# Gated delta-rule attention block with short convolution and gated MLP

A Trainium2 kernel in raw Bass, and a series of changes to it. Each change is traced through the code, then its result is given.

The kernel works through tiles of 128 tokens for two batch rows, and `run` gives every engine one `step` that finishes tile t while it starts tile n, with a Fori loop over the middle tiles. PE does projections, transposes and the chunked delta-rule matmuls (four chunks of 32 tokens) into the eight banks of `PS`; ACT moves PSUM to SBUF and evaluates Exp, Ln, Silu and Square; DVE does the convolution, products, reductions and state updates; Pool expands the gates and solves the triangular systems; SP moves data through DRAM scratch. Buffers such as `sq`, `osq`, `kbq`, `kbT`, `qtT`, `gx` and `so` are reused in every tile. Each `Signal` is a semaphore with a fixed count per tile, and `at(tile, k)` turns that into an absolute value to wait for. Data accesses are ordered by semaphore counts, on one engine as well as between engines.

## The inputs

The reference program's inputs, by name, type and shape:

~~~text
L0_attn_x: float32 [2, 4096, 512]
L0_attn_qk_w: float32 [512, 512]
L0_attn_vg_w: float32 [1024, 512]
L0_attn_o_w: float32 [512, 512]
L0_attn_a_w: float32 [16, 512]
L0_attn_b_w: float32 [16, 512]
L0_attn_b_bias: float32 [16]
L0_attn_beta_bias: float32 [16]
L0_attn_A_log: float32 [16]
L0_attn_dt_bias: float32 [16]
L0_attn_q_conv_w: float32 [256, 1, 4]
L0_attn_k_conv_w: float32 [256, 1, 4]
L0_attn_v_conv_w: float32 [512, 1, 4]
L0_ffn_gate_up_packed: int32 [2816, 64]
L0_ffn_gate_up_scales: float16 [4, 2816]
L0_ffn_down_packed: int32 [512, 176]
L0_ffn_down_scales: float16 [11, 512]
~~~

## The kernel

This version passes the check below. Parts that the changes do not touch are left out, as marked.

~~~python
from contextlib import ExitStack
from itertools import chain
import numpy as np
import concourse.bass as bass
from concourse import mybir
F32 = mybir.dt.float32
F16 = mybir.dt.float16
BF16 = mybir.dt.bfloat16
F32R = mybir.dt.float32r
F8 = mybir.dt.float8e4
I32 = mybir.dt.int32
ALU = mybir.AluOpType
ACT = mybir.ActivationFunctionType
AX = mybir.AxisListType
P = 128
NB = 2
C = 512
KB = C // P
H, DK, DV = 16, 16, 32
HG = 8
NHALF = H // HG
CH = 32
NR = 4
PV = 2 * DV
NC = P // CH
FI = 1408
FM = FI // P
NQKV = 8
TAPS = 4
G_FLOOR = -200.0
NU = 2 * FM
U_PAIRED = 0
EXP = "exp_and_others"
LOG = "natural_log"
SILU = "silu_and_others"
GW = 2 * FI // 4
DW = C // 4
F8_UNIT = 64.0
MAG_BITS = 0x1C1C1C1C
SIGN_BITS = -0x7F7F7F80
class Signal:
    def __init__(self, sem, per):
        self.sem, self.per = sem, per
    def at(self, tile, k):
        if tile is None:
            return self.sem, k
        if isinstance(tile.base, int):
            return self.sem, (tile.base + tile.off) * self.per + k
        return self.sem, tile.base * self.per + (tile.off * self.per + k)
class Tile:
    def __init__(self, base, off, first=False):
        self.base, self.off, self.first = base, off, first
    @property
    def number(self):
        return self.base + self.off
    def next(self):
        return Tile(self.base, self.off + 1)
    def before(self):
        return Tile(self.base, self.off - 1)
def bc(ap, n):
    return ap.unsqueeze(len(ap.shape)).broadcast_to(list(ap.shape) + [n])
def build(nc, A, out):
    NIT = A["x"].shape[1] // P
    scr_a = nc.dram_tensor("scr_a", (NB, NC, CH, H, CH), F32).ap()
    scr_t = nc.dram_tensor("scr_t", (NB, NC, H, CH, CH), F32).ap()
    with ExitStack() as ctx:
        def sb(name, shape, dt=F32):
            return ctx.enter_context(nc.sbuf_tensor(name, shape, dt))
        def signal(name, per):
            return Signal(ctx.enter_context(nc.semaphore("s_" + name)), per)
# ... lines 71 to 104 left out
        R = sb("R", [P, NB, H, DV + DK])
# ... lines 106 to 121 left out
        E = gm
# ... lines 123 to 125 left out
        D = arena[:, 6144:7168].rearrange("p (b h i) -> p b h i", b=NB, h=H)
# ... lines 127 to 129 left out
        Y = sb("Y", [P, NB, H * DK])
        YT = sb("YT", [P, NB, NHALF, P])
        S = sb("S", [P, NC, NB, NHALF, PV])
# ... lines 133 to 157 left out
        PS = ctx.enter_context(nc.psum_tensor("PS", [P, 8, 512], F32))
# ... lines 159 to 174 left out
        cin_done = signal("cin_done", 8)
        tap0_done = signal("tap0_done", 8)
        y_copied = signal("y_copied", 2)
        u_copied = signal("u_copied", 8)
        yt_copied = signal("yt_copied", 1)
        ee_done = signal("ee_done", 1)
        lnz_done = signal("lnz_done", 1)
        ex_done = signal("ex_done", 1)
        silu_done = signal("silu_done", 5)
        fa_scaled = signal("fa_scaled", NU)
        sg_done = signal("sg_done", FM)
        osq_done = signal("osq_done", 2)
        o_copied = signal("o_copied", 2)
        ro_done = signal("ro_done", 2)
        decay_done = signal("decay_done", 2)
        qksq_done = signal("qksq_done", 2)
        qk_kept = signal("qk_kept", 2)
        ot_copied = signal("ot_copied", 2)
        rr_done = signal("rr_done", 2)
        v_copied = signal("v_copied", 2)
        gs_done = signal("gs_done", 2)
        knq_copied = signal("knq_copied", 4)
        kbq_copied = signal("kbq_copied", 4)
        rst_done = signal("rst_done", 2)
        ysq_done = signal("ysq_done", 2)
# ... lines 200 to 207 left out
        ku_masked = signal("ku_masked", 8)
        state_part = signal("state_part", 8)
        state_done = signal("state_done", 8)
        g_part = signal("g_part", 2)
        beta_part = signal("beta_part", 3)
        g_done = signal("g_done", 1)
        halo_out = signal("halo_out", 1)
        fa_second = signal("fa_second", NU)
        fa_third = signal("fa_third", NU)
        fa_done = signal("fa_done", NU)
        h_done = signal("h_done", FM)
        so_done = signal("so_done", 2)
        o_scaled = signal("o_scaled", 2)
        o_gated = signal("o_gated", 2)
        ss_done = signal("ss_done", 2)
        coef_done = signal("coef_done", 6)
        qk_part = signal("qk_part", 4)
        qk_done = signal("qk_done", 2)
        rk_done = signal("rk_done", 2)
        kt_done = signal("kt_done", 2)
        attn_added = signal("attn_added", 2)
        stats_part = signal("stats_part", 2)
        mean_part = signal("mean_part", 1)
        mean_done = signal("mean_done", 1)
        a_done = signal("a_done", 2)
# ... lines 233 to 274 left out
        def hold(eng, sem, value):
            eng.wait_ge(sem, value)
            eng.sem_inc(carrier.sem, 1)
        def paired(w, b):
            o = (w * NB + b) * NHALF * PV
            return PS[:, 0:NR, o:o + NHALF * PV].rearrange("p r (f n) -> p f r n", f=NHALF)
        def by_pair(ap):
            return ap.rearrange("p (f r n) -> p f r n", f=NHALF, r=NR)
# ... lines 283 to 293 left out
        def bank(u, fill):
            return (2 if u % 2 and u > U_PAIRED else 4) + fill
        def unit_before(u):
            return u - 1 if u <= U_PAIRED else u - 2
        def x_rows(c, r):
            return PS[c * CH:(c + 1) * CH, r, :].rearrange("p (k o d) -> p k o d", k=4, d=DK)
        block = ctx.enter_context(nc.Block())
        def run(eng, step):
            step(eng, None, Tile(0, 0, first=True), True)
            with nc.Fori(0, NIT - 2, engines=[eng.engine], hint_back_edge=True) as it:
                step(eng, Tile(it, 0), Tile(it, 1), True)
            step(eng, Tile(NIT - 2, 0), Tile(NIT - 1, 0), False)
            step(eng, Tile(NIT - 1, 0), None, False)
        def sp_step(eng, t, n, more):
# ... lines 308 to 312 left out
            if n:
                for b in range(NB):
                    hold(eng, *a_done.at(n, b + 1))
                    eng.dma_start(scr_a[b].rearrange("c j h i -> (c j) (h i)"), kbq[:, b, :]).then_inc(a_written.sem, 16)
                    hold(eng, *a_written.at(n, 16 * (b + 1)))
                    for c in range(NC):
# ... lines 319 to 331 left out
            eng.dma_start(scr_t[:, :, :, :, :].rearrange("b c h j i -> (b c h) (j i)"),
                          arena[:, 1024:2048]).then_inc(t_written.sem, 16)
            hold(eng, *t_written.at(n, 16))
            for b in range(NB):
# ... lines 336 to 349 left out
                             (sc16[:, :, :], A["gus"])):
                eng.dma_start(dst, src).then_inc(consts_loaded.sem, 16)
            eng.dma_start(dns, A["dns"].unsqueeze(0).broadcast_to([P, FM, C])).then_inc(dns_loaded.sem, 16)
            run(eng, sp_step)
        def split_x(eng, n):
            hold(eng, *xt_copied.at(n, NB))
            if not n.first:
                hold(eng, *gu_out.at(n.before(), 2 * NU))
            eng.tensor_copy(xh[:, :, :], xnT[:, :, :]).then_inc(xh_done.sem, 1)
            hold(eng, *xh_done.at(n, 1))
            eng.tensor_tensor(xl[:, :, :], xnT[:, :, :], xh[:, :, :].bitcast(F32), ALU.subtract).then_inc(xl_done.sem, 1)
        def masked_g(eng, t, n):
            if t:
                hold(eng, *p_done.at(t, NB))
            for b in range(NB):
                eng.tensor_tensor(gm[:, b, :, :], g[:, b, :].unsqueeze(2).broadcast_to([P, H, CH]),
                                  tri[:, :].unsqueeze(1).broadcast_to([P, H, CH]), ALU.mult).then_inc(gm_done.sem, 1)
        def expanded_g(eng, t, n):
            hold(eng, *g_done.at(n, 1))
            if t:
                hold(eng, *sums_out.at(t, 1))
            for b in range(NB):
                eng.tensor_copy(gx[:, b, :].rearrange("p (h d) -> p h d", d=DK),
                                g[:, b, :].unsqueeze(2).broadcast_to([P, H, DK])).then_inc(gx_done.sem, 1)
        def next_tile(eng, t, n):
            hold(eng, *ex_done.at(n, 1))
            if t:
                hold(eng, *state_done.at(t, NB * NC))
            eng.tensor_copy(exs[:, :, :], ex[:, :, 2 * H:]).then_inc(exs_moved.sem, 1)
            hold(eng, *gs_done.at(n, NB))
            if t:
                hold(eng, *o_gated.at(t, NB))
            eng.tensor_copy(gs[:, :, :], gsn[:, :, :]).then_inc(gs_moved.sem, 1)
        def solve(eng, n):
            if not n.first:
# ... lines 385 to 392 left out
            for j in range(CH - 1):
# ... lines 394 to 397 left out
                eng.tensor_tensor(pr, la[:, j, j + 1:].unsqueeze(1).broadcast_to([P, w, r]), bc(lt[:, 0:w, j], r),
                                  ALU.mult).then_inc(solve_part.sem, 1)
                eng.wait_ge(*solve_part.at(n, 2 * j + 1))
                tail = lt[:, 0:w, j + 1:]
                eng.tensor_tensor(tail, tail, pr, ALU.subtract).then_inc((t_done if j == CH - 2 else solve_part).sem, 1)
        def pool_step(eng, t, n, more):
            if n:
                split_x(eng, n)
# ... lines 406 to 410 left out
        def _(eng):
# ... lines 412 to 415 left out
            for m in range(FM):
                eng.wait_ge(f8_done.sem, KB + m // 5 + 1)
                eng.tensor_tensor(wdn[:, m, :], dnp8[:, m, :], dns[:, m, :], ALU.mult).then_inc(wdn_done.sem, 1)
            eng.wait_ge(consts_loaded.sem, 16 * 13)
            run(eng, pool_step)
        def log_variance(eng, m):
            eng.wait_ge(*mean_done.at(m, 1))
            eng.activation(rst[:, :], mv[:, :, 1], ACT.Ln, bias=eps[:, 1:2]).then_inc(rst_done.sem, 1)
        def layer_norm_scale(eng, m):
            eng.wait_ge(*rst_done.at(m, 1))
            eng.activation(rst[:, :], rst[:, :], ACT.Exp, scale=-0.5).then_inc(rst_done.sem, 1)
        def x_transposed(eng, m, before):
            for b in range(NB):
# ... lines 429 to 432 left out
                eng.activation(xnT[:, :, b * P:(b + 1) * P], PS[:, 6 + b, :].rearrange("p (k t) -> p k t", k=KB),
                               ACT.Copy).then_inc(xt_copied.sem, 1)
        def act_step(eng, t, n, more):
            def project(m):
# ... lines 437 to 441 left out
                eng.activation(cin[:, m, :, TAPS - 1:], PS[:, 5 - m % 2, 0:NB * P].rearrange("p (b t) -> p b t", b=NB),
                               ACT.Copy).then_inc(cin_done.sem, 1)
                eng.wait_ge(*cin_done.at(n, m + 1))
                if m == 0:
# ... lines 446 to 450 left out
            def unit(u):
# ... lines 452 to 455 left out
                if u >= 4:
                    eng.wait_ge(*(h_done if u % 2 else sg_done).at(n, m - 1))
                elif not n.first:
                    eng.wait_ge(*(h_done if u % 2 else sg_done).at(n.before(), FM))
                eng.activation(fa[:, u % 4, :], PS[:, bank(u, 0), 0:NB * P], ACT.Copy,
                               scale=sc[:, u % 2, KB * m:KB * m + 1]).then_inc(fa_scaled.sem, 1)
            def gate(m):
                if not n:
                    return
                eng.wait_ge(*fa_done.at(n, 2 * m + 1))
                if m >= 2:
                    eng.wait_ge(*h_done.at(n, m - 1))
                elif not n.first:
                    eng.wait_ge(*h_done.at(n.before(), FM))
                eng.activation(sg[:, m % 2, :], fa[:, 2 * m % 4, :], ACT.Silu).then_inc(sg_done.sem, 1)
            def u_rows(c):
                if not t:
                    return
                s = slice(c * CH, (c + 1) * CH)
                eng.wait_ge(*ys_out.at(t, c + 1))
                for b in range(NB):
                    eng.activation(ub[s, b, :].rearrange("p (r z n) -> p r z n", r=NR, z=2),
                                   PS[s, 0:NR, 0:C // 2].rearrange("p r (z q n) -> p r z q n", z=2, q=NB)[:, :, :, b, :],
                                   ACT.Copy).then_inc(u_copied.sem, 1)
            def qk_silu(m):
                if not n:
                    return
                eng.wait_ge(*taps_done.at(n, m + 1))
                eng.activation(qkv[:, m, :], qkv[:, m, :], ACT.Silu).then_inc(silu_done.sem, 1)
            def qk_squares(b):
                if not n:
                    return
                eng.wait_ge(*qk_turned.at(n, b + 1))
                if n.first and b == 0:
                    eng.wait_ge(wgu_by_act.sem, 2)
                    eng.wait_ge(wgu_by_pool.sem, 2)
                    eng.wait_ge(wdn_done.sem, FM)
                eng.activation(sqk[:, b, :], PS[:, 6 - 2 * b, :], ACT.Square).then_inc(qksq_done.sem, 1)
            def gate_silu(b):
                if not n:
                    return
                eng.wait_ge(*gate_out.at(n, b + 1))
                if t and b == 0:
                    eng.wait_ge(*gs_moved.at(t, 1))
                eng.activation(gsn[:, b, :], PS[:, 5 - b, :], ACT.Silu).then_inc(gs_done.sem, 1)
            def masked_keys(b):
                eng.wait_ge(*kqn_turned.at(n, b + 1))
                if b:
                    eng.wait_ge(*gram_out.at(n, b))
                for e in range(2):
                    eng.activation(knq[:, :, e, :, :], PS[:, 6, :].rearrange("p (w f t) -> p f w t", w=2, f=NHALF),
                                   ACT.Copy, scale=par[:, e:e + 1]).then_inc(knq_copied.sem, 1)
            def other_keys(b):
                eng.wait_ge(*kbq_turned.at(n, b + 1))
                eng.activation(kbT[:, :, :].rearrange("p f t -> p (f t)"), PS[:, 7, 0:NHALF * P],
                               ACT.Copy).then_inc(kbq_copied.sem, 1)
                if t:
                    eng.wait_ge(*qs_out.at(t, NC))
                eng.activation(qtT[:, b, :, :].rearrange("p f t -> p (f t)"), PS[:, 7, NHALF * P:2 * NHALF * P],
                               ACT.Copy).then_inc(kbq_copied.sem, 1)
            def y_rows():
                if not t:
                    return
                eng.wait_ge(*x_out.at(t, 1))
                for b in range(NB):
                    eng.activation(Y[:, b, :].rearrange("p (f r n) -> p r f n", f=NHALF, r=NR),
                                   PS[:, 0:NR, C // 2:3 * C // 4].rearrange("p r (q f n) -> p r q f n", q=NB,
                                                                           f=NHALF)[:, :, b, :, :],
                                   ACT.Copy).then_inc(y_copied.sem, 1)
            def y_columns():
                if not t:
                    return
                eng.wait_ge(*y_turned.at(t, 1))
                eng.activation(YT[:, :, :, :].rearrange("p b f t -> p (b f t)"), PS[:, 7, :], ACT.Copy,
                               scale=-1.0).then_inc(yt_copied.sem, 1)
            def decay(b):
                if not n:
                    return
                eng.wait_ge(*decay_out.at(n, b + 1))
                eng.activation(E[:, b, :, :].rearrange("p h i -> p (h i)"), PS[:, 5 - b, :],
                               ACT.Exp).then_inc(decay_done.sem, 1)
# ... lines 537 to 573 left out
            project(6)
            u_rows(1)
            project(7)
            u_rows(2)
            decay(0)
            u_rows(3)
            decay(1)
            if n:
                masked_keys(0)
            if t:
                eng.wait_ge(*pu_out.at(t, 1))
                for b in range(NB):
                    eng.activation(by_pair(sq[:, b, :]), paired(1, b), ACT.Copy).then_inc(o_copied.sem, 1)
            if n:
                other_keys(0)
            if t:
                for b in range(NB):
                    eng.wait_ge(*o_copied.at(t, b + 1))
                    eng.activation(osq[:, b, :], sq[:, b, :], ACT.Square).then_inc(osq_done.sem, 1)
            eng.preload_act_table_set(LOG)
            if more:
                log_variance(eng, n.next())
            if t:
                eng.wait_ge(*so_done.at(t, NB))
                eng.activation(ro[:, :, :], so[:, :, :], ACT.Ln, bias=eps[:, 2:3], scale=1.0 / DV).then_inc(ro_done.sem, 1)
            eng.preload_act_table_set(EXP)
            if t:
                eng.wait_ge(*ro_done.at(t, 1))
                eng.activation(ro[:, :, :], ro[:, :, :], ACT.Exp, scale=-0.5).then_inc(ro_done.sem, 1)
            if more:
                layer_norm_scale(eng, n.next())
            if n:
                masked_keys(1)
                other_keys(1)
            eng.preload_act_table_set(SILU)
            if n:
                gate_silu(0)
                gate_silu(1)
                eng.wait_ge(*taps_done.at(n, NQKV))
                eng.activation(qkv[:, 4:NQKV, :], qkv[:, 4:NQKV, :], ACT.Silu).then_inc(silu_done.sem, 1)
            if t:
                for b in range(NB):
                    eng.wait_ge(*o_turned.at(t, b + 1))
                    eng.activation(oT[b].rearrange("p k t -> p (k t)"), PS[:, 6 + b, :],
                                   ACT.Copy).then_inc(ot_copied.sem, 1)
            unit(0)
            if not n:
                return
            for b in range(NB):
                eng.wait_ge(*v_turned.at(n, b + 1))
                eng.activation(R[:, b, :, 0:DV], PS[:, b, :].rearrange("p (h v) -> p h v", h=H),
                               ACT.Copy).then_inc(v_copied.sem, 1)
            for m in range(FM):
                if m:
# ... lines 628 to 634 left out
            for i, b in enumerate((1, 0)):
# ... lines 636 to 638 left out
                eng.activation(knq[:, :, :, :, :].rearrange("p f e w t -> p (f e w t)")[:, 0:C], PS[:, b, :],
                               ACT.Square, accum_out=ys[:, b:b + 1]).then_inc(ysq_done.sem, 1)
            eng.wait_ge(*ysq_done.at(n, NB))
            eng.activation(yr[:, :], ys[:, :], ACT.Ln, bias=eps[:, 0:1], scale=1.0 / C).then_inc(yr_done.sem, 1)
# ... lines 643 to 666 left out
        def layer_norm_stats(eng, m):
            eng.wait_ge(*x_loaded.at(m, 16 * NB))
            for b in range(NB):
                eng.bn_stats(st[:, b, :], xt[:, b, :]).then_inc(stats_part.sem, 1)
            hold(eng, *stats_part.at(m, NB))
            eng.bn_aggr(mv[:, 0, :], st[:, 0, :]).then_inc(mean_part.sem, 1)
            eng.bn_aggr(mv[:, 1, :], st[:, 1, :]).then_inc(mean_done.sem, 1)
        def layer_norm_apply(eng, m):
            eng.wait_ge(*rst_done.at(m, 2))
            for b in range(NB):
                eng.tensor_scalar(xt[:, b, :], xt[:, b, :], mv[:, b, 0:1], rst[:, b:b + 1], ALU.subtract,
                                  ALU.mult).then_inc(xn_done.sem, 1)
# ... lines 679 to 689 left out
        def dve_step(eng, t, n, more):
            def conv(m):
                if not n:
                    return
                for k in range(1, TAPS):
                    for mm in (m, m + 1):
                        if k == 1:
                            eng.wait_ge(*tap0_done.at(n, mm + 1))
                        elif mm == m:
                            eng.wait_ge(*taps_part.at(n, 2 * m + 2 * (k - 1)))
                        acc = qkv[:, mm, :].rearrange("p (b t) -> p b t", b=NB)
                        eng.scalar_tensor_tensor(out=acc, in0=cin[:, mm, :, k:k + P], scalar=cw[:, mm, k:k + 1], in1=acc,
                                                 op0=ALU.mult, op1=ALU.add).then_inc(
                            (taps_done if k == TAPS - 1 else taps_part).sem, 1)
            def unit(u):
# ... lines 705 to 708 left out
                for k in range(1, KB):
# ... lines 710 to 714 left out
                    eng.scalar_tensor_tensor(out=fa[:, u % 4, :], in0=PS[:, bank(u, k // 2), k % 2 * NB * P:][:, 0:NB * P],
                                             scalar=sc[:, u % 2, KB * m + k:KB * m + k + 1], in1=fa[:, u % 4, :],
                                             op0=ALU.mult, op1=ALU.add).then_inc(
                        (fa_second, fa_third, fa_done)[k - 1].sem, 1)
            def hidden(m):
# ... lines 720 to 723 left out
                if m == 0:
                    eng.wait_ge(*halo_out.at(n, 1))
                eng.tensor_tensor(inner[:, m, :], fa[:, (2 * m + 1) % 4, :], sg[:, m % 2, :], ALU.mult).then_inc(h_done.sem, 1)
            def state(c):
                if not t:
                    return
                for b in range(NB):
                    i = NB * c + b + 1
                    eng.wait_ge(*ku_out.at(t, c + 1))
                    if c + b == 0:
                        eng.wait_ge(*exs_moved.at(t, 1))
                    eng.tensor_tensor(tmp[:, :, :], PS[:, 7, b * NHALF * PV:(b + 1) * NHALF * PV].rearrange("p (f n) -> p f n", f=NHALF),
                                      bdmask[:, :].unsqueeze(1).broadcast_to([P, NHALF, PV]),
                                      ALU.mult).then_inc(ku_masked.sem, 1)
                    eng.wait_ge(*ku_masked.at(t, i))
                    for f in range(NHALF):
                        k = f * NC + c
                        eng.scalar_tensor_tensor(out=S[:, (c + 1) % NC, b, f, :], in0=S[:, c, b, f, :],
                                                 scalar=exs[:, b, k:k + 1], in1=tmp[:, f, :], op0=ALU.mult,
                                                 op1=ALU.add).then_inc(
                            (state_done if f == NHALF - 1 else state_part).sem, 1)
                    eng.wait_ge(*state_done.at(t, i))
            def gated(b):
                eng.wait_ge(*osq_done.at(t, b + 1))
                eng.tensor_tensor(sq[:, b, :], sq[:, b, :], gs[:, b, :], ALU.mult).then_inc(o_gated.sem, 1)
            def result(b):
                eng.wait_ge(*wo_out.at(t, b + 1))
                eng.tensor_tensor(obuf[:, b, :], obuf[:, b, :], PS[:, 6 + b, :], ALU.add).then_inc(attn_added.sem, 1)
            def keep_rows(b):
                if not n:
                    return
                eng.wait_ge(*qk_turned.at(n, b + 1))
                eng.wait_ge(*qksq_done.at(n, b + 1))
                if t and b == 0:
                    eng.wait_ge(*t_written.at(t, 16))
                eng.tensor_copy(qk_rows[:, b, :], PS[:, 6 - 2 * b, :]).then_inc(qk_kept.sem, 1)
            def sums_of_squares(b):
                if not n:
                    return
                eng.wait_ge(*qksq_done.at(n, b + 1))
                eng.tensor_reduce(ss[:, b, :], sqk[:, b, :].rearrange("p (h d) -> p h d", d=DK), AX.X,
                                  ALU.add).then_inc(ss_done.sem, 1)
            def coefficients():
                if not n:
                    return
                eng.wait_ge(*rr_done.at(n, 2))
                eng.tensor_scalar(cn[:, :, 0:H], rr[:, :, 0:H], float(DK) ** -0.5, None, ALU.mult).then_inc(coef_done.sem, 1)
                eng.tensor_copy(cn[:, :, H:], rr[:, :, H:]).then_inc(coef_done.sem, 1)
                eng.tensor_tensor(ckb[:, :, :], rr[:, :, H:], bet[:, :, :], ALU.mult).then_inc(coef_done.sem, 1)
                eng.wait_ge(*ex_done.at(n, 1))
                eng.tensor_tensor(ckg[:, :, :], rr[:, :, H:], ex[:, :, 0:H], ALU.mult).then_inc(coef_done.sem, 1)
                eng.wait_ge(*coef_done.at(n, 3))
                eng.tensor_tensor(cqg[:, :, :], cn[:, :, 0:H], ex[:, :, 0:H], ALU.mult).then_inc(coef_done.sem, 1)
                eng.tensor_tensor(ckt[:, :, :], ckb[:, :, :], ex[:, :, H:2 * H], ALU.mult).then_inc(coef_done.sem, 1)
            def put(dst, src, coef):
                return eng.tensor_tensor(dst, src, bc(coef, DK), ALU.mult)
            def rows(b):
                return qk_rows[:, b, :].rearrange("p (h d) -> p h d", d=DK)
            def products(b):
                if not n:
                    return
                eng.wait_ge(*qk_kept.at(n, b + 1))
                if t and b == 0:
                    eng.wait_ge(*a_written.at(t, 16 * NB))
                if b == 0:
                    eng.wait_ge(*coef_done.at(n, 5))
                put(kqn[:, b, :].rearrange("p (h d) -> p h d", d=DK), rows(b), cn[:, b, :]).then_inc(qk_part.sem, 1)
                put(kbq[:, b, 0:C // 2].rearrange("p (h d) -> p h d", d=DK), rows(b)[:, H:, :],
                    ckb[:, b, :]).then_inc(qk_part.sem, 1)
                put(kbq[:, b, C // 2:].rearrange("p (h d) -> p h d", d=DK), rows(b)[:, 0:H, :],
                    cqg[:, b, :]).then_inc(qk_done.sem, 1)
            def keys_for_R(b):
                if not n:
                    return
                if t and b == 0:
                    eng.wait_ge(*x_out.at(t, 1))
                put(R[:, b, :, DV:], rows(b)[:, H:, :], ckg[:, b, :]).then_inc(rk_done.sem, 1)
            def keys_for_state():
                if not n:
# ... lines 803 to 807 left out
            def gram_products(b):
                if not n:
                    return
                eng.wait_ge(*gram_out.at(n, b + 1))
                eng.wait_ge(*decay_done.at(n, b + 1))
                eng.wait_ge(*kbq_turned.at(n, b + 1))
                def heads(ap):
                    return ap.rearrange("p (f g e i) -> p g f (e i)", f=NHALF, g=4, e=2)
                Gq = PS[:, 0:4, 0:4 * CH].rearrange("p g (f n) -> p g f n", f=NHALF)
                Gk = PS[:, 0:4, 4 * CH:8 * CH].rearrange("p g (f n) -> p g f n", f=NHALF)
                Eb = E[:, b, :, :].rearrange("p h i -> p (h i)")
                eng.tensor_tensor(heads(kbq[:, b, :]), Gk, heads(Eb), ALU.mult).then_inc(a_done.sem, 1)
                eng.tensor_tensor(heads(D[:, b, :, :].rearrange("p h i -> p (h i)")), Gq, heads(Eb),
                                  ALU.mult).then_inc(p_done.sem, 1)
            if n:
                if not n.first:
# ... lines 824 to 826 left out
                eng.tensor_tensor(z[:, :, :], PS[:, 6, 0:NB * 2 * H].rearrange("p (b n) -> p b n", b=NB),
                                  biasS[:, :].unsqueeze(1).broadcast_to([P, NB, 2 * H]), ALU.add).then_inc(z_done.sem, 1)
                eng.wait_ge(*z_done.at(n, 1))
                eng.tensor_scalar(zz[:, :, :], z[:, :, :], -1.0, None, ALU.mult).then_inc(zneg_done.sem, 1)
                eng.wait_ge(*zneg_done.at(n, 1))
                eng.tensor_tensor(zz[:, :, 0:H], z[:, :, 0:H], zz[:, :, 0:H], ALU.min).then_inc(zabs_done.sem, 1)
            conv(0)
            if n:
                eng.wait_ge(*lnz_done.at(n, 1))
                eng.scalar_tensor_tensor(out=g[:, :, :], in0=z[:, :, 0:H], scalar=0.0, in1=lnz[:, :, :], op0=ALU.max,
                                         op1=ALU.add).then_inc(g_part.sem, 1)
                eng.tensor_scalar(bet[:, :, :], ee[:, :, H:], 1.0, None, ALU.add).then_inc(beta_part.sem, 1)
                eng.wait_ge(*g_part.at(n, 1))
                eng.tensor_tensor(g[:, :, :], g[:, :, :], negA[:, :].unsqueeze(1).broadcast_to([P, NB, H]),
                                  ALU.mult).then_inc(g_part.sem, 1)
                eng.wait_ge(*beta_part.at(n, 1))
                eng.reciprocal(bet[:, :, :], bet[:, :, :]).then_inc(beta_part.sem, 1)
                eng.wait_ge(*g_part.at(n, 2))
                eng.tensor_scalar(g[:, :, :], g[:, :, :], G_FLOOR, None, ALU.max).then_inc(g_done.sem, 1)
                eng.wait_ge(*beta_part.at(n, 2))
                eng.tensor_scalar(bet[:, :, :], bet[:, :, :], 2.0, None, ALU.mult).then_inc(beta_part.sem, 1)
            conv(2)
            keep_rows(0)
            sums_of_squares(0)
            conv(4)
            keep_rows(1)
            sums_of_squares(1)
            state(0)
            coefficients()
            products(0)
            state(1)
            products(1)
            if n and more:
                layer_norm_stats(eng, n.next())
            state(2)
            conv(6)
            if n:
                eng.tensor_copy(halo[:, :, :, :], cin[:, :, :, P:]).then_inc(halo_out.sem, 1)
            state(3)
            if t:
                for b in range(NB):
                    eng.wait_ge(*osq_done.at(t, b + 1))
                    eng.tensor_reduce(so[:, b, :], osq[:, b, :].rearrange("p (h v) -> p h v", v=DV), AX.X,
                                      ALU.add).then_inc(so_done.sem, 1)
                eng.wait_ge(*gs_moved.at(t, 1))
                gated(0)
                gated(1)
            gram_products(0)
            if t:
                eng.wait_ge(*ro_done.at(t, 2))
                eng.wait_ge(*o_gated.at(t, NB))
                for b in range(NB):
                    oh = sq[:, b, :].rearrange("p (h v) -> p h v", v=DV)
                    eng.tensor_tensor(oh, oh, bc(ro[:, b, :], DV), ALU.mult).then_inc(o_scaled.sem, 1)
            keys_for_R(0)
            keys_for_R(1)
            keys_for_state()
            gram_products(1)
            if n and more:
                layer_norm_apply(eng, n.next())
# ... lines 887 to 897 left out
            for i, b in enumerate((1, 0)):
                if i == 0:
                    eng.wait_ge(*yr_done.at(n, 2))
                eng.scalar_tensor_tensor(out=obuf[:, b, :], in0=PS[:, b, :], scalar=yr[:, b:b + 1],
                                         in1=obuf[:, b, :], op0=ALU.mult, op1=ALU.add).then_inc(out_done.sem, 1)
        @block.vector
        def _(eng):
# ... lines 905 to 911 left out
            eng.tensor_copy(identb[:, :], ident[:, :]).then_inc(consts_done.sem, 1)
            eng.tensor_tensor(biasS[:, :], bias[:, 0, :], bias[:, 1, :], ALU.add).then_inc(consts_done.sem, 1)
            eng.wait_ge(consts_done.sem, 2)
            eng.tensor_scalar(negm[:, :], tri[:, :], 1.0, 30000.0, ALU.subtract, ALU.mult).then_inc(consts_done.sem, 1)
            eng.wait_ge(alog_exp.sem, 1)
            eng.tensor_scalar(negA[:, :], negA[:, :], -1.0, None, ALU.mult).then_inc(consts_done.sem, 1)
            eng.tensor_scalar(sc[:, 0, :], sc16[:, 0, :], F8_UNIT, None, ALU.mult).then_inc(consts_done.sem, 1)
            eng.tensor_scalar(sc[:, 1, :], sc16[:, 1, :], F8_UNIT * F8_UNIT, None, ALU.mult).then_inc(consts_done.sem, 1)
            layer_norm_apply(eng, first)
            eng.wait_ge(gup_loaded.sem, 32)
# ... lines 922 to 935 left out
        def pe_step(eng, t, n, more):
# ... lines 937 to 972 left out
            def unit(u):
                half_unit(u, 0)
                half_unit(u, 1)
# ... lines 976 to 1033 left out
            def gate(b, kb):
                if not n:
                    return
                if kb == 0:
                    eng.wait_ge(*decay_done.at(n, b + 1))
                    if n.first and b == 0:
                        eng.wait_ge(wg_loaded.sem, 16)
                        eng.wait_ge(wo_loaded.sem, 16)
                ins = eng.matmul(PS[:, 5 - b, :], xnT[:, kb, b * P:(b + 1) * P], wg[:, kb, :], start=(kb == 0),
                                 stop=(kb == KB - 1))
                if kb == KB - 1:
                    ins.then_inc(gate_out.sem, 1)
# ... lines 1046 to 1062 left out
            def k_times_u(c):
                if not t:
                    return
                s = slice(c * CH, (c + 1) * CH)
                if c == 0:
                    hold(eng, *kt_done.at(t, NB))
                for b in range(NB):
                    hold(eng, *u_copied.at(t, NB * c + b + 1))
                    for f in range(NHALF):
                        for r in range(NR):
                            o = (b * NHALF + f) * PV
                            ins = eng.matmul(PS[r * 32:(r + 1) * 32, 7, o:o + PV],
                                             kt[s, b, f * P + r * 32:f * P + (r + 1) * 32],
                                             u[b][s, r, :, f, :, :].rearrange("p z e l -> p e z l"), start=True,
                                             stop=True, skip_group_check=True)
                ins.then_inc(ku_out.sem, 1)
            def q_times_s(c):
                if not t:
                    return
                s = slice(c * CH, (c + 1) * CH)
                for b in range(NB):
                    for f in range(NHALF):
                        for r in range(NR):
                            q = slice(r * 32, (r + 1) * 32)
                            ins = eng.matmul(paired(1, b)[s, f, r, :], qtT[q, b, f, s], S[q, c, b, f, :],
                                             start=(b + f == 0), stop=False, skip_group_check=True)
                ins.then_inc(qs_out.sem, 1)
            def p_times_u(c):
                if not t:
                    return
                s = slice(c * CH, (c + 1) * CH)
                hold(eng, *qs_out.at(t, c + 1))
                for b in range(NB):
                    for h in range(H):
                        f, r, e = h // HG, h % HG // 2, h % 2
                        ins = eng.matmul(paired(1, b)[s, f, r, e * DV:(e + 1) * DV], D[s, b, h, :],
                                         u[b][s, r, :, f, e, :], start=False, stop=True, skip_group_check=True)
                if c == NC - 1:
                    ins.then_inc(pu_out.sem, 1)
            def turn_kqn(b):
                if not n:
                    return
                eng.wait_ge(*qk_done.at(n, b + 1))
                if b:
                    eng.wait_ge(*knq_copied.at(n, 2 * b))
                else:
                    eng.wait_ge(*ex_done.at(n, 1))
                for m in range(4):
                    ins = eng.transpose(PS[:, 6, m * P:(m + 1) * P], kqn[:, b, m * P:(m + 1) * P], ident[:, :])
                ins.then_inc(kqn_turned.sem, 1)
            def turn_kbq(b):
                if not n:
                    return
                if b:
                    eng.wait_ge(*kbq_copied.at(n, 2 * b))
                else:
                    eng.wait_ge(*qk_done.at(n, 1))
                    if t:
                        eng.wait_ge(*ku_masked.at(t, NB * NC))
                for m in range(4):
                    ins = eng.transpose(PS[:, 7, m * P:(m + 1) * P], kbq[:, b, m * P:(m + 1) * P], ident[:, :])
                ins.then_inc(kbq_turned.sem, 1)
            def gram(b):
                if not n:
                    return
                hold(eng, *knq_copied.at(n, 2 * (b + 1)))
                hold(eng, *kbq_copied.at(n, 2 * (b + 1)))
                if b:
                    hold(eng, *p_done.at(n, b))
                elif t:
                    hold(eng, *o_copied.at(t, NB))
                for f in range(NHALF):
                    for c in range(NC):
                        s = slice(c * CH, (c + 1) * CH)
                        for q in range(4):
                            r = slice(q * 32, (q + 1) * 32)
                            o = PS[s, q, 0:8 * CH].rearrange("p (w n i) -> p n w i", w=2, i=CH)[:, 2 * f:2 * f + 2, :, :]
                            ins = eng.matmul(o, kbT[r, f, s], knq[r, f, :, :, s], start=True, stop=True,
                                             skip_group_check=True)
                ins.then_inc(gram_out.sem, 1)
            def turn_o():
                if not t:
                    return
                for b in range(NB):
                    eng.wait_ge(*o_scaled.at(t, b + 1))
                    if n and b == 0:
                        eng.wait_ge(*knq_copied.at(n, 2 * NB))
                        eng.wait_ge(*kbq_copied.at(n, 2 * NB))
                    for m in range(KB):
                        ins = eng.transpose(PS[:, 6 + b, m * P:(m + 1) * P], sq[:, b, m * P:(m + 1) * P], ident[:, :])
                    ins.then_inc(o_turned.sem, 1)
# ... lines 1154 to 1185 left out
            if t:
                eng.wait_ge(*y_copied.at(t, NB))
                for b in range(NB):
                    for f in range(NHALF):
                        o = (b * NHALF + f) * P
                        ins = eng.transpose(PS[:, 7, o:o + P], Y[:, b, f * P:(f + 1) * P], ident[:, :])
                ins.then_inc(y_turned.sem, 1)
            decay_sums()
            y_times_s(0)
            project(6)
            k_times_u(0)
            q_times_s(0)
            y_times_s(1)
            project(7)
            k_times_u(1)
            q_times_s(1)
            p_times_u(0)
            y_times_s(2)
            log_decay(0)
            k_times_u(2)
            q_times_s(2)
            p_times_u(1)
            y_times_s(3)
            log_decay(1)
            turn_kqn(0)
            k_times_u(3)
            q_times_s(3)
            p_times_u(2)
            gate(0, 0)
            gate(0, 1)
            p_times_u(3)
            turn_kbq(0)
            gate(0, 2)
            gate(0, 3)
            gram(0)
            gate(1, 0)
            turn_kqn(1)
            turn_kbq(1)
            gate(1, 1)
            gate(1, 2)
            gate(1, 3)
            gram(1)
            turn_o()
            if not n:
                for b in range(NB):
                    to_wo(b, 0)
                    to_wo(b, 1)
                return
            unit(0)
            eng.wait_ge(*p_done.at(n, NB))
            for b in range(NB):
                eng.wait_ge(*silu_done.at(n, NC + 1))
                for m in range(4):
                    ins = eng.transpose(PS[:, b, m * P:(m + 1) * P], qkv[:, 4 + m, b * P:(b + 1) * P], ident[:, :])
# ... lines 1240 to 1257 left out
        def _(eng):
            eng.wait_ge(consts_loaded.sem, 16 * 13)
            eng.wait_ge(zeroed.sem, 5)
            eng.wait_ge(consts_done.sem, 4)
            transpose_x(eng, Tile(0, 0, first=True), None)
            run(eng, pe_step)
# ... lines 1264 to 1278 left out
def _byte_rows(packed):
    b = np.ascontiguousarray(packed).view(np.uint8)
    return np.ascontiguousarray(b.T).view(np.int32)
# ... lines 1282 to 1302 left out
def _program(nc, arrays):
    A = {k: nc.dram_tensor("in_" + k, v.shape, mybir.dt.from_np(v.dtype), kind="ExternalInput").ap()
         for k, v in arrays.items()}
    out = nc.dram_tensor("out", arrays["x"].shape, F32, kind="ExternalOutput").ap()
    build(nc, A, out)
# ... lines 1308 to 1317 left out
~~~

## The check

Each version is built for the chip and then run in the instruction-level simulator with its race detector on. The run must end, and the outputs must be finite and agree with the reference within bounds. A version can fail by a data race (a PSUM bank conflict among them), a semaphore race, a deadlock, NaN or inf, wrong values, a read of memory that it has not written, or a refusal by the build. The simulator fills memory that was never written with NaN and refuses most reads of bytes that still belong to an earlier tile.

## Change 1, to the kernel above

~~~diff
--- before.py
+++ after.py
@@ -184,7 +184,6 @@
         fa_scaled = signal("fa_scaled", NU)
         sg_done = signal("sg_done", FM)
         osq_done = signal("osq_done", 2)
-        o_copied = signal("o_copied", 2)
         ro_done = signal("ro_done", 2)
         decay_done = signal("decay_done", 2)
         qksq_done = signal("qksq_done", 2)
@@ -217,6 +216,7 @@
         fa_done = signal("fa_done", NU)
         h_done = signal("h_done", FM)
         so_done = signal("so_done", 2)
+        o_part = signal("o_part", 2)
         o_scaled = signal("o_scaled", 2)
         o_gated = signal("o_gated", 2)
         ss_done = signal("ss_done", 2)
@@ -583,13 +583,9 @@
             if t:
                 eng.wait_ge(*pu_out.at(t, 1))
                 for b in range(NB):
-                    eng.activation(by_pair(sq[:, b, :]), paired(1, b), ACT.Copy).then_inc(o_copied.sem, 1)
+                    eng.activation(by_pair(osq[:, b, :]), paired(1, b), ACT.Square).then_inc(osq_done.sem, 1)
             if n:
                 other_keys(0)
-            if t:
-                for b in range(NB):
-                    eng.wait_ge(*o_copied.at(t, b + 1))
-                    eng.activation(osq[:, b, :], sq[:, b, :], ACT.Square).then_inc(osq_done.sem, 1)
             eng.preload_act_table_set(LOG)
             if more:
                 log_variance(eng, n.next())
@@ -602,11 +598,10 @@
                 eng.activation(ro[:, :, :], ro[:, :, :], ACT.Exp, scale=-0.5).then_inc(ro_done.sem, 1)
             if more:
                 layer_norm_scale(eng, n.next())
+            eng.preload_act_table_set(SILU)
             if n:
                 masked_keys(1)
                 other_keys(1)
-            eng.preload_act_table_set(SILU)
-            if n:
                 gate_silu(0)
                 gate_silu(1)
                 eng.wait_ge(*taps_done.at(n, NQKV))
@@ -744,8 +739,11 @@
                             (state_done if f == NHALF - 1 else state_part).sem, 1)
                     eng.wait_ge(*state_done.at(t, i))
             def gated(b):
-                eng.wait_ge(*osq_done.at(t, b + 1))
-                eng.tensor_tensor(sq[:, b, :], sq[:, b, :], gs[:, b, :], ALU.mult).then_inc(o_gated.sem, 1)
+                for f in range(NHALF):
+                    hs = slice(f * HG * DV, (f + 1) * HG * DV)
+                    eng.tensor_tensor(sq[:, b, hs].rearrange("p (r n) -> p r n", r=NR), paired(1, b)[:, f, :, :],
+                                      gs[:, b, hs].rearrange("p (r n) -> p r n", r=NR), ALU.mult).then_inc(
+                        (o_gated if f == NHALF - 1 else o_part).sem, 1)
             def result(b):
                 eng.wait_ge(*wo_out.at(t, b + 1))
                 eng.tensor_tensor(obuf[:, b, :], obuf[:, b, :], PS[:, 6 + b, :], ALU.add).then_inc(attn_added.sem, 1)
@@ -864,13 +862,14 @@
                 eng.tensor_copy(halo[:, :, :, :], cin[:, :, :, P:]).then_inc(halo_out.sem, 1)
             state(3)
             if t:
-                for b in range(NB):
-                    eng.wait_ge(*osq_done.at(t, b + 1))
-                    eng.tensor_reduce(so[:, b, :], osq[:, b, :].rearrange("p (h v) -> p h v", v=DV), AX.X,
-                                      ALU.add).then_inc(so_done.sem, 1)
+                eng.wait_ge(*pu_out.at(t, 1))
                 eng.wait_ge(*gs_moved.at(t, 1))
                 gated(0)
                 gated(1)
+                eng.wait_ge(*osq_done.at(t, NB))
+                for b in range(NB):
+                    eng.tensor_reduce(so[:, b, :], osq[:, b, :].rearrange("p (h v) -> p h v", v=DV), AX.X,
+                                      ALU.add).then_inc(so_done.sem, 1)
             gram_products(0)
             if t:
                 eng.wait_ge(*ro_done.at(t, 2))
@@ -1130,7 +1129,8 @@
                 if b:
                     hold(eng, *p_done.at(n, b))
                 elif t:
-                    hold(eng, *o_copied.at(t, NB))
+                    hold(eng, *o_gated.at(t, NB))
+                    hold(eng, *osq_done.at(t, NB))
                 for f in range(NHALF):
                     for c in range(NC):
                         s = slice(c * CH, (c + 1) * CH)
@@ -1211,20 +1211,18 @@
             k_times_u(3)
             q_times_s(3)
             p_times_u(2)
-            gate(0, 0)
-            gate(0, 1)
             p_times_u(3)
             turn_kbq(0)
-            gate(0, 2)
-            gate(0, 3)
+            for kb in range(KB):
+                gate(0, kb)
             gram(0)
             gate(1, 0)
             turn_kqn(1)
             turn_kbq(1)
             gate(1, 1)
             gate(1, 2)
+            gram(1)
             gate(1, 3)
-            gram(1)
             turn_o()
             if not n:
                 for b in range(NB):
~~~

The change drops the ACT copy of paired(1, b) into sq: ACT squares PSUM into osq, DVE's gated multiplies PSUM by gs into sq, and the SILU preload, gates and gram(1) are reordered. Two things are to be checked: whether both engines' reads of paired(1, b) are safe together and end before gram(0) writes those banks, and whether gram(0)'s holds on o_gated and osq_done can always be met.

`paired(1, b)` is `PS[:, 0:NR, o:o + NHALF * PV]` with o = (2 + b) * 128: columns 256–383 for b = 0 and 384–511 for b = 1, in banks 0 to 3, on all partitions. ACT squares both after `pu_out.at(t, 1)`. DVE's gated(0) and gated(1) read the same banks after `pu_out.at(t, 1)` and `gs_moved.at(t, 1)`; the wait on osq_done now stands behind them. Pool raised gs_moved for tile t in the step before, so it counts none of these squares. One PE signal releases both engines and neither waits for the other.

The Trainium skill's PSUM page forbids two engines in one bank and 32-partition quadrant at the same time, reads against reads and disjoint columns included. DVE's first gated read and ACT's Square therefore conflict on bank 0.

gram(0)'s holds on `o_gated.at(t, NB)` and `osq_done.at(t, NB)` rest on p_times_u(3) and k_times_u(3), both earlier in PE's queue. They keep PE's writes behind both readers, but they do not order ACT against DVE.

Verdict: it fails with a data race.

Result: the version failed with a data race.

~~~text
PsumBankConflict: PSUM bank conflict (core 0): DVE READ(PS) and the earlier Activation READ(PS) both use PSUM bank 0, partitions 0-31, and nothing orders them: the earlier instruction is Activation instruction #142 and engine DVE is only synchronized with Activation instructions through #137. Two engines may not access one 2048-byte PSUM bank within the same 32-partition quadrant at the same time, reads included and whether or not their bytes overlap (here partitions 0-127 on Activation and 0-127 on DVE): the bank is one single-ported RAM per partition and the hardware does not arbitrate. On trn2 the NEFF runs to completion and NRT reports TRAINIUM_NC_ERROR_TYPE_PSUM_COLLISION (NRT_EXEC_COMPLETED_WITH_ERR, code 1004), a colliding read can return corrupted data and a colliding Activation or DVE write is mostly dropped; measured for every pairing of a PE write, an Activation read or write and a DVE read or write in one block, clean across quadrants and across banks. Order the two with a semaphore wait, or put them on different banks. (neuron-cc's scheduler fences such pairs, in a pass concourse does not run; Tile serializes the accesses to each PSUM bank.)
[cut]
~~~

## Change 2, to the kernel above

~~~diff
--- before.py
+++ after.py
@@ -602,6 +602,7 @@
                 eng.activation(ro[:, :, :], ro[:, :, :], ACT.Exp, scale=-0.5).then_inc(ro_done.sem, 1)
             if more:
                 layer_norm_scale(eng, n.next())
+            eng.preload_act_table_set(SILU)
             if n:
                 masked_keys(1)
                 other_keys(1)
~~~

The change adds a preload of the SILU table set on ACT after layer_norm_scale, before masked_keys(1) and other_keys(1), and keeps the later preload. Two things are to be checked: whether every activation between the two preloads uses a function the SILU set holds, and whether all Exp work on ro and rst is issued before the first of them.

Between the new `eng.preload_act_table_set(SILU)` and the old one stand only masked_keys(1) and other_keys(1). masked_keys(1) issues two activations into knq, one for each e, and other_keys(1) issues one into kbT and one into qtT. All four are `ACT.Copy`. The Trainium skill's page on activation LUTs says that copy is a filler function present in every table set, so these four give the same bytes with the SILU set active. The old preload then names a set that is already in place, and gate_silu finds Silu in it.

The Exp on ro, `eng.activation(ro[:, :, :], ro[:, :, :], ACT.Exp, scale=-0.5)`, and the Exp on rst inside layer_norm_scale are both issued above the new line. ACT's queue is strict FIFO and a table load is one of its own instructions, so neither Exp can meet the SILU set.

The added line carries no wait and no then_inc. knq_copied and kbq_copied still rise by 4 in each tile, and no wait changes its value or the activation it guards.

Verdict: it passes the check.

Result: the version passed the check.

## Change 3, to the kernel above

~~~diff
--- before.py
+++ after.py
@@ -359,13 +359,13 @@
             hold(eng, *xh_done.at(n, 1))
             eng.tensor_tensor(xl[:, :, :], xnT[:, :, :], xh[:, :, :].bitcast(F32), ALU.subtract).then_inc(xl_done.sem, 1)
         def masked_g(eng, t, n):
+            hold(eng, *g_done.at(n, 1))
             if t:
                 hold(eng, *p_done.at(t, NB))
             for b in range(NB):
                 eng.tensor_tensor(gm[:, b, :, :], g[:, b, :].unsqueeze(2).broadcast_to([P, H, CH]),
                                   tri[:, :].unsqueeze(1).broadcast_to([P, H, CH]), ALU.mult).then_inc(gm_done.sem, 1)
         def expanded_g(eng, t, n):
-            hold(eng, *g_done.at(n, 1))
             if t:
                 hold(eng, *sums_out.at(t, 1))
             for b in range(NB):
@@ -474,7 +474,7 @@
                 s = slice(c * CH, (c + 1) * CH)
                 eng.wait_ge(*ys_out.at(t, c + 1))
                 for b in range(NB):
-                    eng.activation(ub[s, b, :].rearrange("p (r z n) -> p r z n", r=NR, z=2),
+                    eng.activation(kbq[s, b, :].rearrange("p (r z n) -> p r z n", r=NR, z=2),
                                    PS[s, 0:NR, 0:C // 2].rearrange("p r (z q n) -> p r z q n", z=2, q=NB)[:, :, :, b, :],
                                    ACT.Copy).then_inc(u_copied.sem, 1)
             def qk_silu(m):
~~~

The change moves the hold on g_done from expanded_g to masked_g and makes u_rows write its copy of PSUM into kbq instead of ub. Two things are to be checked: whether every Pool read of g, in masked_g and expanded_g alike, comes after g_done for that tile, and whether k_times_u and p_times_u read through u the bytes that u_rows writes.

Pool reads g twice: masked_g multiplies it into gm, and expanded_g copies it into gx. DVE's last write of g is the `G_FLOOR` maximum, which raises g_done. Of these two only expanded_g holds on g_done in the kernel; in the first step, where t is None, masked_g has no hold at all. That kernel passes, so expanded_g is called ahead of masked_g and its one hold covers both reads.

With the hold moved into masked_g, it stands behind the copy into gx. In the first step expanded_g has no hold left, because `if t:` skips sums_out. split_x, the first call of pool_step, holds on xt_copied, raised by ACT, and xh_done, raised by Pool itself. Neither counts a DVE write of g, so the copy into gx races the write that raises g_done.

u_copied now counts writes into kbq, while k_times_u and p_times_u still read `u[b]`, whose bytes u_rows used to fill as ub. That is a second fault, but u_rows returns when t is None, so the read of g in the first step comes first.

Verdict: it fails with a data race.

Result: the version failed with a data race.

~~~text
RaceCondition: Single-core race (core 0)
READ(g) without proper synchronization with prior op WRITE(g) which is DVE instruction #53, but this READ is only synchronized with DVE instructions through #38.
Prior Instruction I-1937 : DVE TensorScalarPtr wait:S[s_g_part]>=2 out=[dt.float32@g_set:[[32, 128], [1, 32]]] in=[dt.float32@g_set:[[32, 128], [1, 32]], -200] op0=AluOpType.max reverse0=False op1=AluOpType.bypass reverse1=False apply_transpose=False is_tensor_scalar_addr=False is_scalar_tensor_tensor=False is_tensor_tensor_scan=False negate_second_output=False  update:S[s_g_done]++1
Current Instruction I-299 :  PL TensorCopy out=[dt.float32@gx_set:[[512, 128], [1, 256]]] in=[dt.float32@g_set:[[32, 128], [1, 16], [0, 16]]]  update:S[s_gx_done]++1
~~~

## Change 4, to the kernel above

~~~diff
--- before.py
+++ after.py
@@ -1211,12 +1211,10 @@
             k_times_u(3)
             q_times_s(3)
             p_times_u(2)
-            gate(0, 0)
-            gate(0, 1)
             p_times_u(3)
             turn_kbq(0)
-            gate(0, 2)
-            gate(0, 3)
+            for kb in range(KB):
+                gate(0, kb)
             gram(0)
             gate(1, 0)
             turn_kqn(1)
~~~

The change reorders PE's work so that p_times_u(3) and turn_kbq(0) come before all four gate(0, kb) matmuls, which now run together before gram(0). Two things are to be checked: whether gate(0, 0) writes PS bank 5 only after decay(0) has read it, and whether turn_kbq(0)'s waits on qk_done and ku_masked can be met without any gate(0, kb).

gate(0, 0) writes `PS[:, 5 - b, :]`, which is bank 5, after `eng.wait_ge(*decay_done.at(n, b + 1))`. ACT's decay(0) reads that same bank into E and raises decay_done on the reading activation. The wait is inside the call, so the write follows the read wherever the call stands. Now gate(0, 0) to gate(0, 3) are adjacent; p_times_u(3), in banks 0 to 3, and turn_kbq(0), in bank 7, are issued before them.

turn_kbq(0) waits on `qk_done.at(n, 1)` and, with t, on `ku_masked.at(t, NB * NC)`, a count of 8. DVE's products(0) raises the first after qk_kept, coef_done and a_written. state(0) to state(3) raise the eight after ku_out 1 to 4, and k_times_u(3), the last of these, is earlier in PE's queue.

A gate raises gate_out only `if kb == KB - 1:`, so gate(0, 0) and gate(0, 1) signal nothing and delaying them withholds nothing. gate(0, 3) stood behind turn_kbq(0) already. p_times_u(3) holds on `qs_out.at(t, c + 1)`, met by q_times_s(3) above it.

Verdict: it passes the check.

Result: the version passed the check.

## Change 5, to the kernel above

~~~diff
--- before.py
+++ after.py
@@ -365,7 +365,6 @@
                 eng.tensor_tensor(gm[:, b, :, :], g[:, b, :].unsqueeze(2).broadcast_to([P, H, CH]),
                                   tri[:, :].unsqueeze(1).broadcast_to([P, H, CH]), ALU.mult).then_inc(gm_done.sem, 1)
         def expanded_g(eng, t, n):
-            hold(eng, *g_done.at(n, 1))
             if t:
                 hold(eng, *sums_out.at(t, 1))
             for b in range(NB):
@@ -474,7 +473,7 @@
                 s = slice(c * CH, (c + 1) * CH)
                 eng.wait_ge(*ys_out.at(t, c + 1))
                 for b in range(NB):
-                    eng.activation(ub[s, b, :].rearrange("p (r z n) -> p r z n", r=NR, z=2),
+                    eng.activation(kbq[s, b, :].rearrange("p (r z n) -> p r z n", r=NR, z=2),
                                    PS[s, 0:NR, 0:C // 2].rearrange("p r (z q n) -> p r z q n", z=2, q=NB)[:, :, :, b, :],
                                    ACT.Copy).then_inc(u_copied.sem, 1)
             def qk_silu(m):
@@ -510,7 +509,7 @@
                 eng.activation(kbT[:, :, :].rearrange("p f t -> p (f t)"), PS[:, 7, 0:NHALF * P],
                                ACT.Copy).then_inc(kbq_copied.sem, 1)
                 if t:
-                    eng.wait_ge(*qs_out.at(t, NC))
+                    eng.wait_ge(*qs_out.at(t, 1))
                 eng.activation(qtT[:, b, :, :].rearrange("p f t -> p (f t)"), PS[:, 7, NHALF * P:2 * NHALF * P],
                                ACT.Copy).then_inc(kbq_copied.sem, 1)
             def y_rows():
~~~

The change removes the hold on g_done from expanded_g, makes u_rows write kbq instead of ub, and lowers the qs_out count that other_keys waits for from NC to 1. Two things are to be checked: whether Pool's reads of g are still ordered after g_done, and whether k_times_u and p_times_u read through u the bytes that u_rows writes.

expanded_g copies `g[:, b, :]` into gx, and the removed line was its hold on g_done. masked_g, the other Pool reader, holds only on `p_done.at(t, NB)`, a count of the tile before. In the first step t is None, so both run without any hold. split_x, which opens pool_step, holds on xt_copied, 2 from ACT, and xh_done, 1 from Pool itself. DVE writes g in three instructions, the last with `G_FLOOR` raising g_done, and none of Pool's holds named here counts them. Pool's copy into gx therefore reads g with DVE's final write unordered.

u_rows now fills `kbq[s, b, :]` and raises u_copied, while k_times_u and p_times_u read `u[b]`, whose bytes it used to fill as ub. That is a second fault. u_rows returns when t is None, so the race on g in the first step is met before it.

The lower qs_out count does no damage: ACT has already waited on `pu_out.at(t, 1)`, which p_times_u(3) raises after its hold on `qs_out.at(t, c + 1)`, a count of 4.

Verdict: it fails with a data race.

Result: the version failed with a data race.

~~~text
RaceCondition: Single-core race (core 0)
READ(g) without proper synchronization with prior op WRITE(g) which is DVE instruction #53, but this READ is only synchronized with DVE instructions through #38.
Prior Instruction I-1931 : DVE TensorScalarPtr wait:S[s_g_part]>=2 out=[dt.float32@g_set:[[32, 128], [1, 32]]] in=[dt.float32@g_set:[[32, 128], [1, 32]], -200] op0=AluOpType.max reverse0=False op1=AluOpType.bypass reverse1=False apply_transpose=False is_tensor_scalar_addr=False is_scalar_tensor_tensor=False is_tensor_tensor_scan=False negate_second_output=False  update:S[s_g_done]++1
Current Instruction I-299 :  PL TensorCopy out=[dt.float32@gx_set:[[512, 128], [1, 256]]] in=[dt.float32@g_set:[[32, 128], [1, 16], [0, 16]]]  update:S[s_gx_done]++1
~~~

## Change 6, on top of change 4

~~~diff
--- before.py
+++ after.py
@@ -584,12 +584,11 @@
                 eng.wait_ge(*pu_out.at(t, 1))
                 for b in range(NB):
                     eng.activation(by_pair(sq[:, b, :]), paired(1, b), ACT.Copy).then_inc(o_copied.sem, 1)
+                for b in range(NB):
+                    eng.wait_ge(*o_copied.at(t, b + 1))
+                    eng.activation(osq[:, b, :], sq[:, b, :], ACT.Square).then_inc(osq_done.sem, 1)
             if n:
                 other_keys(0)
-            if t:
-                for b in range(NB):
-                    eng.wait_ge(*o_copied.at(t, b + 1))
-                    eng.activation(osq[:, b, :], sq[:, b, :], ACT.Square).then_inc(osq_done.sem, 1)
             eng.preload_act_table_set(LOG)
             if more:
                 log_variance(eng, n.next())
@@ -602,11 +601,10 @@
                 eng.activation(ro[:, :, :], ro[:, :, :], ACT.Exp, scale=-0.5).then_inc(ro_done.sem, 1)
             if more:
                 layer_norm_scale(eng, n.next())
+            eng.preload_act_table_set(SILU)
             if n:
                 masked_keys(1)
                 other_keys(1)
-            eng.preload_act_table_set(SILU)
-            if n:
                 gate_silu(0)
                 gate_silu(1)
                 eng.wait_ge(*taps_done.at(n, NQKV))
@@ -1221,8 +1219,8 @@
             turn_kbq(1)
             gate(1, 1)
             gate(1, 2)
+            gram(1)
             gate(1, 3)
-            gram(1)
             turn_o()
             if not n:
                 for b in range(NB):
~~~

The change runs ACT's squares into osq before other_keys(0), moves the SILU preload before masked_keys(1), and places gram(1) between gate(1, 2) and gate(1, 3). Two things are to be checked: whether other_keys(0) can follow the o_copied waits without blocking work those waits need, and whether gram(1) leaves gate(1, kb)'s open accumulation intact and has holds that can be met before gate_out.

The squares wait on `o_copied.at(t, b + 1)`, raised by ACT's own copies just above, and those need only pu_out. In the version it starts from, p_times_u(3), which raises pu_out, precedes turn_kbq(0) on PE. other_keys(0) follows the squares and waits on kbq_turned; turn_kbq(0) needs qk_done and ku_masked, which DVE raises before its first wait on osq_done. The squares thus hold back nothing they wait for. DVE's reductions of osq in the tile before were waited for by Ln through so_done. Between the moved SILU preload and gate_silu, masked_keys(1) and other_keys(1) use only `ACT.Copy`, a function of every set.

gate(1, kb) accumulates in `PS[:, 5 - b, :]`, bank 4. gram(1) writes `PS[s, q, 0:8 * CH]`, banks 0 to 3. By the Trainium skill's PSUM page a starting matmul clears written-bits only in its own bank, so bank 4 keeps its partial sum.

gram(1) holds on `knq_copied` 4 and `kbq_copied` 4, from masked_keys(1) and other_keys(1), which ACT issues before gate_silu. Its third hold, `p_done.at(n, b)`, comes from gram_products(0), which waits on gram_out, decay_done and kbq_turned. None of these needs gate(1, 3)'s gate_out.

Verdict: it passes the check.

Result: the version passed the check.
